# A change to a kernel

A Trainium2 kernel in raw Bass. Each change is traced through the code before it is run; then its result is given, and at the end why.

## The inputs

The reference program's inputs, by name, type and shape:

~~~text
x: float32 [4, 256, 128]
ctx_1024: float32 [4, 256, 128]
mask_BxSxS2_bk1: bool [4, 256, 256]
L0_attn_w_kv_down: float32 [128, 128]
L0_attn_w_kv_up: float32 [128, 2048]
L0_attn_w_q: float32 [128, 1024]
L0_attn_w_out: float32 [1024, 128]
L0_xattn_Wq_c: float32 [128, 128]
L0_xattn_bq_c: float32 [128]
L0_xattn_Wk_s: float32 [128, 128]
L0_xattn_bk_s: float32 [128]
L0_xattn_Wv_s: float32 [128, 128]
L0_xattn_bv_s: float32 [128]
L0_xattn_Wq_s: float32 [128, 128]
L0_xattn_bq_s: float32 [128]
L0_xattn_Wk_c: float32 [128, 128]
L0_xattn_bk_c: float32 [128]
L0_xattn_Wv_c: float32 [128, 128]
L0_xattn_bv_c: float32 [128]
L0_xattn_Wg: float32 [128, 256]
L0_xattn_bg: float32 [128]
L0_ffn_wqkv: float32 [2, 128, 1536]
L0_ffn_q_scale: float32 [2, 64]
L0_ffn_k_scale: float32 [2, 64]
L0_ffn_wo: float32 [2, 512, 128]
L0_ffn_ln_g: float32 [2, 128]
L0_ffn_ln_b: float32 [2, 128]
L0_ffn_w1: float32 [2, 128, 682]
L0_ffn_b1: float32 [2, 682]
L0_ffn_w2: float32 [2, 341, 128]
L0_ffn_b2: float32 [2, 128]
L1_attn_ln_g: float32 [128]
L1_attn_ln_b: float32 [128]
L1_attn_W_in: float32 [512, 128]
L1_attn_conv_w: float32 [256, 4]
L1_attn_conv_b: float32 [256]
L1_attn_W_x: float32 [40, 256]
L1_attn_W_dt: float32 [256, 8]
L1_attn_dt_bias: float32 [256]
L1_attn_A_log: float32 [256, 16]
L1_attn_D: float32 [256]
L1_attn_W_out: float32 [128, 256]
L1_xattn_W_q: float32 [128, 128]
L1_xattn_b_q: float32 [128]
L1_xattn_W_k: float32 [128, 128]
L1_xattn_b_k: float32 [128]
L1_xattn_W_v: float32 [128, 128]
L1_xattn_b_v: float32 [128]
L1_xattn_W_out: float32 [128, 128]
L1_xattn_b_out: float32 [128]
L1_ffn_w1: float32 [512, 128]
L1_ffn_conv_w: float32 [512, 1, 3]
L1_ffn_conv_b: float32 [512]
L1_ffn_w2: float32 [128, 512]
L2_attn_in_proj_weight: float32 [384, 128]
L2_attn_in_proj_bias: float32 [384]
L2_attn_rel_pos_keys: float32 [33, 128]
L2_attn_out_w: float32 [128, 128]
L2_attn_out_b: float32 [128]
L2_xattn_wq: float32 [128, 128]
L2_xattn_bq: float32 [128]
L2_xattn_wk: float32 [128, 128]
L2_xattn_bk: float32 [128]
L2_xattn_wo: float32 [128, 128]
L2_xattn_bo: float32 [128]
L2_ffn_gate_w: float32 [8, 128]
L2_ffn_w_gate: float32 [8, 128, 176]
L2_ffn_w_up: float32 [8, 128, 176]
L2_ffn_w_down: float32 [8, 176, 128]
L2_ffn_sw_gate: float32 [128, 176]
L2_ffn_sw_up: float32 [128, 176]
L2_ffn_sw_down: float32 [176, 128]
L2_ffn_shared_gate_w: float32 [1, 128]
L3_attn_Wq: float32 [128, 128]
L3_attn_Wk: float32 [128, 128]
L3_attn_Wv: float32 [128, 128]
L3_attn_Wo: float32 [128, 128]
L3_attn_slopes: float32 [16]
L3_xattn_Wq: float32 [128, 1024]
L3_xattn_Wk: float32 [128, 1024]
L3_xattn_Wv: float32 [128, 1024]
L3_xattn_Wo: float32 [1024, 128]
L3_xattn_bo: float32 [128]
L3_ffn_shared_up: float32 [512, 128]
L3_ffn_shared_gate: float32 [512, 128]
L3_ffn_shared_down: float32 [128, 512]
L3_ffn_routed_up: float32 [7, 512, 128]
L3_ffn_routed_gate: float32 [7, 512, 128]
L3_ffn_routed_down: float32 [7, 128, 512]
L3_ffn_router_w: float32 [7, 128]
~~~

## The kernel

This version passes the check below. Parts that the changes do not touch are left out, as marked.

~~~python
import numpy as np
import concourse.bass as bass
from concourse import mybir
from contextlib import ExitStack
F32 = mybir.dt.float32
BF16 = mybir.dt.bfloat16
U8 = mybir.dt.uint8
ALU = mybir.AluOpType
ACT = mybir.ActivationFunctionType
AX = mybir.AxisListType
P = 128
B, S = 4, 256
# ... lines 13 to 17 left out
        self.sem, self.before, self.per = sem, before, per
    def at(self, it, k, ahead=0):
        return it * self.per + (self.before + ahead * self.per + k)
# ... lines 21 to 27 left out
        before = self.total[name]
# ... lines 29 to 32 left out
        self.sem, self.totals, self.name = sem, totals, name
        self.before, self.k, self.it, self.loops, self.per = 0, 0, None, 0, 0
    def enter(self, it):
        self.before += self.k
        self.it, self.k = it, 0
# ... lines 38 to 43 left out
        self.it, self.k = None, 0
# ... lines 45 to 55 left out
class Core:
    def __init__(self, ctx, nc, totals):
# ... lines 58 to 80 left out
        self.x_ready = self.sig("x_ready", 2, 1)
# ... lines 82 to 94 left out
class LayerEnd:
    def __init__(self, c, z_ready, last=False, early=False, counted=0):
# ... lines 97 to 105 left out
        if not last:
            self.x_next = c.sig("x_ready", 2, 1)
        c.x_ready = None if last else self.x_next
# ... lines 109 to 168 left out
class Attention:
    H = 16
    def __init__(self, c, D, wq, wk, wv, wo, kv, wlat=None, causal=None, mask=None,
# ... lines 172 to 184 left out
        self.x_ready = c.x_ready
# ... lines 186 to 197 left out
        self.zeros = s("zeros", 1, 1) if D == 64 else None
        self.mask_ready = s("mask_ready", 1) if mask is not None else None
# ... lines 200 to 214 left out
        self.QZ = t(1024, 16, 256)
# ... lines 216 to 251 left out
    def tensor(self, pe):
        c, PS = self.c, self.c.PS
        pe.wait_ge(self.x_ready.sem, self.x_ready.at(0, 2))
# ... lines 255 to 273 left out
        def scores(it, h, prev):
# ... lines 275 to 289 left out
            if h == 0 and self.mask is not None:
                pe.wait_ge(self.mask_ready.sem, self.mask_ready.at(it, 1))
            for col, t, n in self.spans():
                masked = self.causal is not None or self.mask is not None
                ins = pe.matmul(PS[:, h % 2, col:col + n], self.QZ[:, h, t * P:(t + 1) * P], keys[:, 0:n],
# ... lines 295 to 418 left out
        if self.D == 64:
# ... lines 420 to 424 left out
            pe.wait_ge(self.zeros.sem, self.zeros.at(0, 1))
        self.parts(pe, part)
    def scalar(self, a):
        c, PS = self.c, self.c.PS
        a.wait_ge(self.x_ready.sem, self.x_ready.at(0, 2))
# ... lines 430 to 446 left out
        def head_queries(h, inc=1):
            a.activation(self.QZ[:, h, :], PS[:, 5, 0:256], ACT.Identity, bias=self.qb[:, h:h + 1],
# ... lines 449 to 500 left out
    def vector(self, v):
        c, PS = self.c, self.c.PS
        v.wait_ge(self.x_ready.sem, self.x_ready.at(0, 2))
        if self.causal is not None:
            v.tensor_copy(c.CMB[:, :], self.causal)
        if self.D == 8:
# ... lines 507 to 511 left out
            for h in range(8, 16):
                v.tensor_scalar(self.QZ[:, h, :], PS[:, 7, 0:256], self.qm[:, h:h + 1], self.qb[:, h:h + 1],
                                ALU.mult, ALU.add).then_inc(self.q_dve.sem, 1)
        c.dve.link(v, v.memset(self.nm[:, :, :], 0.0))
        def mask(it, d):
            v.tensor_scalar(self.MB, self.mask[:, bass.ds(it * 2 + 2 * d, 2), :], NEG, None, ALU.mult)\
                .then_inc(self.mask_ready.sem, 1)
        def queries(it, d, q, bank):
            v.wait_ge(self.qp_done.sem, self.qp_done.at(it, q + 1, d))
            src = PS[:, bank, 0:256]
            v.tensor_scalar(self.QZ[0:64, 2 * q, :], src[0:64], self.scale, None, ALU.mult)
            v.tensor_scalar(self.QZ[64:128, 2 * q + 1, :], src[64:128], self.scale, None, ALU.mult)\
# ... lines 524 to 611 left out
    def gpsimd(self, g):
        if self.D == 64:
            g.wait_ge(self.x_ready.sem, self.x_ready.at(0, 2))
            g.memset(self.QZ[0:64, 1:16:2, :], 0.0)
            g.memset(self.QZ[64:128, 0:16:2, :], 0.0).then_inc(self.zeros.sem, 1)
# ... lines 617 to 624 left out
class Experts:
    ITERS, TOK, NT = 2, 512, 4
    def __init__(self, c, n_routed, full, rest, wgu, wrest, wdown, wdrest, router, iota, gated, tiny):
# ... lines 628 to 633 left out
        self.x_ready = c.x_ready
# ... lines 635 to 660 left out
    def tensor(self, pe):
        c, PS = self.c, self.c.PS
        pe.wait_ge(self.x_ready.sem, self.x_ready.at(0, 2))
# ... lines 664 to 797 left out
class BitLinear:
    def __init__(self, c, w1, w2, cw, cb):
        self.c, self.w1, self.w2, self.cw, self.cb = c, w1, w2, cw, cb
        self.x_ready = c.x_ready
# ... lines 802 to 911 left out
    def vector(self, v):
# ... lines 913 to 916 left out
        v.wait_ge(self.x_ready.sem, self.x_ready.at(0, 2))
# ... lines 918 to 969 left out
class TwoWay:
    def __init__(self, c, w, bq, bk, bv, wg, nbg):
        self.c, self.w, self.bq, self.bk, self.bv, self.wg, self.nbg = c, w, bq, bk, bv, wg, nbg
        self.x_ready = c.x_ready
# ... lines 974 to 1072 left out
    def scalar(self, a):
        c, PS = self.c, self.c.PS
        a.wait_ge(self.x_ready.sem, self.x_ready.at(0, 2))
# ... lines 1076 to 1109 left out
    def vector(self, v):
# ... lines 1111 to 1114 left out
        v.wait_ge(self.x_ready.sem, self.x_ready.at(0, 2))
# ... lines 1116 to 1175 left out
class BandedAttention(Attention):
    hpc, NC, NPT = 4, 4, 8
    def __init__(self, c, wq, wk, wv, wo, slopes, rel, band, headmask, spare):
# ... lines 1179 to 1181 left out
        self.x_ready = c.x_ready
# ... lines 1183 to 1202 left out
        self.QZ = t(768, 16, 256)
# ... lines 1204 to 1211 left out
    def tensor(self, pe):
# ... lines 1213 to 1225 left out
        def scores(it, h):
# ... lines 1227 to 1230 left out
            for w, (q0, k0) in enumerate(WINDOWS):
                ins = pe.matmul(PS[0:WIN_Q, h % 2, w * P:(w + 1) * P], self.QZ[:, h, q0:q0 + WIN_Q],
# ... lines 1233 to 1289 left out
    def scalar(self, a):
        c, PS = self.c, self.c.PS
        a.wait_ge(self.x_ready.sem, self.x_ready.at(0, 2))
# ... lines 1293 to 1326 left out
    def vector(self, v):
# ... lines 1328 to 1336 left out
        v.wait_ge(self.x_ready.sem, self.x_ready.at(0, 2))
# ... lines 1338 to 1387 left out
    def gpsimd(self, g):
        def pair(h):
            g.tensor_tensor(self.QZ[:, h:h + 2, :], self.QB.unsqueeze(1).to_broadcast([P, 2, 256]),
# ... lines 1391 to 1410 left out
class FourTokenAttention:
    def __init__(self, c, win, bin_, relk, wout, bout):
        self.c, self.win, self.bin, self.relk, self.wout, self.bout = c, win, bin_, relk, wout, bout
        self.x_ready = c.x_ready
# ... lines 1415 to 1436 left out
    def tensor(self, pe):
        c, PS = self.c, self.c.PS
        pe.wait_ge(self.x_ready.sem, self.x_ready.at(0, 2))
# ... lines 1440 to 1528 left out
class Mamba:
    N = 16
    SILU = 11
    def __init__(self, c, g, b, win, cw, cb, wdt_in, wbc, wdt, bdt, alog, Dv, wout, onehot):
# ... lines 1533 to 1535 left out
        self.x_ready = c.x_ready
# ... lines 1537 to 1593 left out
    def tensor(self, pe):
        c, PS = self.c, self.c.PS
        pe.wait_ge(self.x_ready.sem, self.x_ready.at(0, 2))
# ... lines 1597 to 1802 left out
                    v.wait_ge(self.acc_ready.sem, self.acc_ready.at(it, n - 2))
                cc = PS[:, 6 + n % 2, 0:256].unsqueeze(1).to_broadcast([P, 2, 256])
                v.tensor_tensor(two(self.hC[:, n % 3, :]), two(self.h[:, n % 2, :]), cc, ALU.mult)\
                    .then_inc(self.hc_ready.sem, 1)
            for n in range(self.N + 1):
                if n < self.N:
                    scan(n)
                if n >= 1:
                    outputs(n - 1)
                if more and 2 <= n < 10:
                    convolve(it, 1, (n - 2) // 4, (n - 2) % 4)
                if more and n == self.SILU + 3:
                    arguments(it, 1)
            v.wait_ge(self.acc_ready.sem, self.acc_ready.at(it, self.N))
            v.wait_ge(self.sz_ready.sem, self.sz_ready.at(it, 1))
            link(v.tensor_tensor(self.y, two(PS[:, 0, :]), self.yD, ALU.add))
            v.tensor_tensor(self.y, self.y, self.sz, ALU.mult).then_inc(self.yg_ready.sem, 1)
            if more and self.SILU + 3 > self.N:
                arguments(it, 1)
            if more:
                parts(it, 1)
            v.wait_ge(self.y_done.sem, self.y_done.at(it, 1))
            z, x = c.Z[:, bass.ds(it * 2, 2), :], c.X[:, bass.ds(it * 2, 2), :]
            link(v.tensor_tensor(z, two(PS[:, 3, 0:256]), x, ALU.add))
            v.tensor_tensor(z, z, x, ALU.add).then_inc(self.z_ready.sem, 1)
            if more:
                steps_of_time(it, 1)
        for j in range(2):
            for k in range(4):
                convolve(0, 0, j, k)
        arguments(0, 0)
        parts(0, 0)
        steps_of_time(0, 0)
        with v.Fori(0, B - 1) as it:
            c.dve.enter(it)
            batch(it, True)
        c.dve.leave(B - 1)
        batch(B - 1, False)
        v.wait_ge(self.z_ready.sem, self.z_ready.at(B - 1, 1))
    def gpsimd(self, g):
        c = self.c
        with g.Fori(0, B) as it:
            g.wait_ge(self.z_ev.sem, self.z_ev.at(it, 1))
            g.wait_ge(self.yg_ready.sem, self.yg_ready.at(it, 0))
            g.tensor_tensor(self.sz, self.szn, c.one.unsqueeze(1).to_broadcast([P, 2, 256]), ALU.mult)\
                .then_inc(self.sz_ready.sem, 1)
            g.wait_ge(self.dtu_ready.sem, self.dtu_ready.at(it, 1))
            for n in range(self.N):
                g.wait_ge(self.bs_ready.sem, self.bs_ready.at(it, n + 1))
                if n >= 3:
                    g.wait_ge(self.sc_ready.sem, self.sc_ready.at(it, n - 2))
                b = self.bs[:, n % 3, :].unsqueeze(1).to_broadcast([P, 2, 256])
                g.tensor_tensor(two(self.dB[:, n % 3, :]), self.dtu, b, ALU.mult).then_inc(self.db_ready.sem, 1)
def rotary_tables():
    f = np.float32
    half = np.arange(0, 64, 2, dtype=f)
    inv = (f(1.0) / f(10000.0) ** (half / f(64))).astype(f)
    t = np.arange(S, dtype=f)
    fr = t[:, None] * inv[None, :]
    fr = np.concatenate([fr, fr], -1).astype(f)
    base = ((half + f(0.4 * 64)) / f(1.4 * 64)).astype(f)
    power = ((t - S // 2) / f(32.0)).astype(f)
    scale = (base[None, :] ** power[:, None]).astype(f)
    scale = np.concatenate([scale, scale], -1)
    cos, sin = np.cos(fr).astype(f), np.sin(fr).astype(f)
    sin[:, 0:32] *= -1
    return np.stack([cos * scale * 8, sin * scale * 8, cos / scale, sin / scale], 1).astype(f)
def local_masks():
    i, j = np.arange(64)[:, None], np.arange(P)[None, :]
    first = np.where(j <= i, 0.0, NEG)
    later = np.where((j <= i + 64) & (j >= i), 0.0, NEG)
    m = np.stack([first, later, later, later], 1)
    return np.concatenate([m, m], 0).astype(np.float32)
class LocalLayer:
    KEYS = (0, 0, 64, 128)
    HID = (P, P, 85)
    def __init__(self, c, depth, wqkv, qs, ks, wo, lg, lb, w1, b1, w2, w2r, b2, tables, maskb):
        self.c, self.depth = c, depth
        self.wqkv, self.qs, self.ks, self.wo, self.lg, self.lb = wqkv, qs, ks, wo, lg, lb
        self.w1, self.b1, self.w2, self.w2r, self.b2, self.tables, self.maskb = w1, b1, w2, w2r, b2, tables, maskb
# ... lines 1883 to 1888 stand in the diff
        self.ab_done = s("ab_done", 4)
        self.qk_sum = s("qk_sum", 4)
        self.ssq_used = s("ssq_used", 4)
        self.sum_ready = s("sum_ready", 1)
        self.nrm_ready = s("nrm_ready", 1)
        self.inv_ready = s("inv_ready", 1)
        self.qk0_ready = s("qk0_ready", 2)
        self.qk1_ready = s("qk1_ready", 2)
        self.v_ev = s("v_ev", 3)
        self.tr_done = s("tr_done", 4)
        self.tr_ev = s("tr_ev", 4)
        self.s_done = s("s_done", 4)
        self.mx_done = s("mx_done", 4)
        self.e_done = s("e_done", 4)
        self.r_done = s("r_done", 4)
        self.pn_done = s("pn_done", 4)
        self.t_done = s("t_done", 4)
        self.pt_ev = s("pt_ev", 4)
        self.o_done = s("o_done", 4)
        self.o_ev = s("o_ev", 4)
        self.y_done = s("y_done", 1)
        self.x1_ready = s("x1_ready", 1)
        self.x1t_done = s("x1t_done", 1)
        self.h2_ready = s("h2_ready", 1)
        self.h2_done = s("h2_done", 1)
        self.var_ready = s("var_ready", 1)
        self.sd_ready = s("sd_ready", 1)
        self.n_ready = s("n_ready", 1)
        self.n_done = s("n_done", 1)
        self.n_ev = s("n_ev", 1)
        self.ag_done = s("ag_done", 6)
        self.g_ready = s("g_ready", 3)
        self.hid_ready = s("hid_ready", 3)
        self.f_done = s("f_done", 1)
        self.z_ready = s("z_ready" if depth else "x2_ready", 1)
        self.x2t_done = None if depth else s("x2t_done", 1)
        self.out_ready = None if depth else s("out_ready", 1)
        t = c.take
        self.XI, self.XIT = t(0, T, P), t(1024, 1024)
        self.Hs = t(2048, 256)
        self.tab = t(2304, 2, 256)
        self.SQ = t(2816, 512)
        self.ssq = t(3328, 4, 8)
        self.inv = t(3360, 4, 8)
        self.nrm = c.small[:, 96:128].rearrange("p (i h) -> p i h", h=8)
        self.nrt = c.small[:, 128:160].rearrange("p (i h) -> p i h", h=8)
        self.QA = t(3400, 4, 512)
        self.QB = t(5448, 2, 512)
        self.QZ = t(6472, 8, 256)
        self.KT = t(8520, 4, 256)
        self.V = t(9544, 3, 512)
        self.Pr = t(11080, 3, 512)
        self.PT = t(12616, 2, 512)
        self.OT = t(13640, 4, 256)
        self.X1 = t(14664, 2, 128)
        self.H2 = t(14920, 256)
        self.HN = t(15176, 2, 128)
        self.HNT = t(15432, 256)
        self.GE = t(15688, 2, 256)
        self.HD = t(16200, 3, 256)
        self.MBK = t(16968, 256).bitcast(BF16)
        self.nm, self.ss, self.ri = (c.small[:, 16 * i:16 * i + 16].rearrange("p (c w) -> p c w", w=4) for i in range(3))
        self.st, self.mv2, self.sd2, self.rs2 = c.small[:, 64:76], c.small[:, 80:84], c.small[:, 84:86], c.small[:, 86:88]
    def source(self, it, ahead=0):
        c = self.c
        if self.depth == 0:
            return c.X[:, bass.ds(it * 2 + 2 * ahead, 2), :], c.XT
# ... lines 1956 to 1962 stand in the diff
            if i >= 2:
                pe.wait_ge(self.sq_done.sem, self.sq_done.at(it, i - 1, d))
            t, j = divmod(i, 2)
            pe.matmul(PS[:, j, :], self.Hs[:, t * P:(t + 1) * P], self.wqkv[:, j * 512:(j + 1) * 512],
                      start=True, stop=True).then_inc(self.p_done.sem, 1)
        def project_v(it, d, w):
            if w == 2:
                pe.wait_ge(self.v_ev.sem, self.v_ev.at(it, 1, d))
            k0 = 64 * w
            pe.matmul(PS[:, 2 + w % 2, :], self.Hs[:, k0:k0 + P], self.wqkv[:, 1024:1536], start=True, stop=True)\
                .then_inc(self.p_done.sem, 1)
        def turn(it, d, i):
            if i == 0:
                pe.wait_ge(self.v_ev.sem, self.v_ev.at(it, 3, d))
            if i >= 2:
                pe.wait_ge(self.tr_ev.sem, self.tr_ev.at(it, i - 1, d))
            ready = self.qk0_ready if i < 2 else self.qk1_ready
            pe.wait_ge(ready.sem, ready.at(it, i % 2 + 1, d))
            for k in range(4):
                ins = pe.transpose(PS[:, 3 - i % 2, k * P:(k + 1) * P], self.QA[:, i, k * P:(k + 1) * P], c.ident)
            ins.then_inc(self.tr_done.sem, 1)
        def scores(it, k):
            if k == 0:
                pe.wait_ge(self.tr_ev.sem, self.tr_ev.at(it, 4))
            if k >= 2:
                pe.wait_ge(self.e_done.sem, self.e_done.at(it, k - 1))
            pe.matmul(PS[:, k % 2, :], c.IDB[:, :], self.MBK, start=True, stop=False, skip_group_check=True)
            for w in range(4):
                for r in range(2):
                    ins = pe.matmul(PS[64 * r:64 * r + 64, k % 2, w * P:(w + 1) * P],
                                    self.QZ[:, 2 * k + r, w * 64:w * 64 + 64],
                                    self.KT[:, k, self.KEYS[w]:self.KEYS[w] + P],
                                    start=False, stop=True, skip_group_check=True)
            ins.then_inc(self.s_done.sem, 1)
        def transposes(it, k):
            pe.wait_ge(self.pn_done.sem, self.pn_done.at(it, k + 1))
            if k >= 2:
                pe.wait_ge(self.pt_ev.sem, self.pt_ev.at(it, k - 1))
            for w in range(4):
                ins = pe.transpose(PS[:, 2 + k % 2, w * P:(w + 1) * P], self.Pr[:, k % 3, w * P:(w + 1) * P], c.ident)
            ins.then_inc(self.t_done.sem, 1)
        def values(it, k):
            pe.wait_ge(self.pt_ev.sem, self.pt_ev.at(it, k + 1))
            if k == 1 and self.depth:
                pe.wait_ge(self.z_ready.sem, self.z_ready.at(it, 0))
            if k >= 2:
                pe.wait_ge(self.o_ev.sem, self.o_ev.at(it, k - 1))
            for w in range(4):
                ins = pe.matmul(PS[:, 4 + k % 2, w * P:(w + 1) * P], self.V[:, self.KEYS[w] // 64, k * P:(k + 1) * P],
                                self.PT[:, k % 2, w * P:(w + 1) * P], start=True, stop=True)
            ins.then_inc(self.o_done.sem, 1)
        def gate_up(it, f):
            m, at = self.HID[f], f * P
            if f == 2:
                pe.wait_ge(self.hid_ready.sem, self.hid_ready.at(it, 1))
            pe.matmul(PS[0:m, 4 + f % 2, 0:256], self.w1[:, at:at + m], self.HNT, start=True, stop=True)\
                .then_inc(self.ag_done.sem, 1)
            pe.matmul(PS[0:m, 6 + f % 2, 0:256], self.w1[:, 341 + at:341 + at + m], self.HNT, start=True, stop=True)\
                .then_inc(self.ag_done.sem, 1)
        def batch(it, more):
            scores(it, 0)
            scores(it, 1)
            for k in range(4):
                if k + 2 < 4:
                    scores(it, k + 2)
                transposes(it, k)
                if k >= 1:
                    values(it, k - 1)
            if more:
                project(it, 1, 0)
                project(it, 1, 1)
            values(it, 3)
            pe.wait_ge(self.o_ev.sem, self.o_ev.at(it, 4))
            for t in range(2):
                for k in range(4):
                    ins = pe.matmul(PS[:, 6, t * P:(t + 1) * P], self.OT[:, k, t * P:(t + 1) * P], self.wo[:, k, :],
                                    start=(k == 0), stop=(k == 3))
            ins.then_inc(self.y_done.sem, 1)
            if more:
                project_v(it, 1, 0)
                project_v(it, 1, 1)
            pe.wait_ge(self.x1_ready.sem, self.x1_ready.at(it, 1))
            for t in range(2):
                ins = pe.transpose(PS[:, 7, t * P:(t + 1) * P], self.X1[:, t, :], c.ident)
            ins.then_inc(self.x1t_done.sem, 1)
            if more:
                project(it, 1, 2)
            pe.wait_ge(self.h2_ready.sem, self.h2_ready.at(it, 1))
            for t in range(2):
                ins = pe.transpose(PS[:, 6, t * P:(t + 1) * P], self.H2[:, t * P:(t + 1) * P], c.ident)
            ins.then_inc(self.h2_done.sem, 1)
            if more:
                project(it, 1, 3)
                project_v(it, 1, 2)
            pe.wait_ge(self.n_ready.sem, self.n_ready.at(it, 1))
            for t in range(2):
                ins = pe.transpose(PS[:, 7, t * P:(t + 1) * P], self.HN[:, t, :], c.ident)
            ins.then_inc(self.n_done.sem, 1)
            pe.wait_ge(self.n_ev.sem, self.n_ev.at(it, 1))
            gate_up(it, 0)
            gate_up(it, 1)
            if more:
                turn(it, 1, 0)
                turn(it, 1, 1)
            gate_up(it, 2)
            if more:
                turn(it, 1, 2)
                turn(it, 1, 3)
            for f, m in enumerate(self.HID):
                pe.wait_ge(self.hid_ready.sem, self.hid_ready.at(it, max(2, f + 1)))
                w = self.w2[:, f, :] if f < 2 else self.w2r[0:m, :]
                for t in range(2):
                    ins = pe.matmul(PS[:, 5, t * P:(t + 1) * P], self.HD[0:m, f, t * P:(t + 1) * P], w,
                                    start=(f == 0 and t == 0), stop=(f == 2), skip_group_check=True)
            ins.then_inc(self.f_done.sem, 1)
            if self.depth == 0:
                pe.wait_ge(self.z_ready.sem, self.z_ready.at(it, 1))
                for t in range(2):
                    ins = pe.transpose(PS[:, 7, t * P:(t + 1) * P], self.HN[:, t, :], c.ident)
                ins.then_inc(self.x2t_done.sem, 1)
        for i in range(2):
            project(0, 0, i)
        for w in range(2):
            project_v(0, 0, w)
        for i in (2, 3):
            project(0, 0, i)
# ... lines 2089 to 2094 stand in the diff
    def scalar(self, a):
        c, PS = self.c, self.c.PS
        a.wait_ge(self.x_ready.sem, self.x_ready.at(0, 2))
        if self.depth:
            a.wait_ge(self.prev_out.sem, self.prev_out.at(B - 1, 1))
        def shift(it, d):
            _, XT = self.source(it)
            a.activation(self.Hs[64:128, 1:256], XT[64:128, bass.ds(it * S + d * S, S - 1)], ACT.Copy)
            a.activation(self.Hs[0:64, :], XT[0:64, bass.ds(it * S + d * S, S)], ACT.Copy).then_inc(self.h_ready.sem, 1)
        def square(it, d, i):
            a.wait_ge(self.ab_done.sem, self.ab_done.at(it, i + 1, d))
            if i:
                a.wait_ge(self.ssq_used.sem, self.ssq_used.at(it, i, d))
            a.activation(self.SQ, PS[:, i % 2, :], ACT.Square).then_inc(self.sq_done.sem, 1)
        def value(it, d, w):
            a.wait_ge(self.p_done.sem, self.p_done.at(it, (3, 4, 7)[w], d))
            a.activation(self.V[:, w, :], PS[:, 2 + w % 2, :], ACT.Copy).then_inc(self.v_ev.sem, 1)
        def norms(it, d):
            a.wait_ge(self.sum_ready.sem, self.sum_ready.at(it, 1, d))
            a.activation(self.nrm, self.ssq, ACT.Sqrt).then_inc(self.nrm_ready.sem, 1)
        def exps(it, k):
            a.wait_ge(self.mx_done.sem, self.mx_done.at(it, k + 1))
            if k >= 3:
                a.wait_ge(self.t_done.sem, self.t_done.at(it, k - 2))
            for w in range(4):
                s = slice(w * P, (w + 1) * P)
                ins = a.activation(self.Pr[:, k % 3, s], PS[:, k % 2, s], ACT.Exp, bias=self.nm[:, k, w:w + 1],
                                   scale=1.0, accum_out=self.ss[:, k, w:w + 1])
            ins.then_inc(self.e_done.sem, 1)
        def out(it, k):
            a.wait_ge(self.o_done.sem, self.o_done.at(it, k + 1))
            for r in range(2):
                s = slice(64 * r, 64 * r + 64)
                src = PS[s, 4 + k % 2, :].rearrange("p (w q) -> p w q", w=4)[:, :, s]
                ins = a.activation(self.OT[s, k, :].rearrange("p (w q) -> p w q", w=4), src, ACT.Copy)
            ins.then_inc(self.o_ev.sem, 1)
        def batch(it, more):
            exps(it, 0)
            exps(it, 1)
            if more:
                shift(it, 1)
            exps(it, 2)
            exps(it, 3)
            for k in range(4):
                out(it, k)
            if more:
                square(it, 1, 0)
            a.wait_ge(self.x1t_done.sem, self.x1t_done.at(it, 1))
            a.activation(self.H2[64:128, 1:256], PS[64:128, 7, 0:255], ACT.Copy)
            a.activation(self.H2[0:64, :], PS[0:64, 7, 0:256], ACT.Copy).then_inc(self.h2_ready.sem, 1)
            if more:
                value(it, 1, 0)
                value(it, 1, 1)
                square(it, 1, 1)
            a.wait_ge(self.var_ready.sem, self.var_ready.at(it, 1))
            a.activation(self.sd2, self.mv2.rearrange("p (t k) -> p t k", k=2)[:, :, 1], ACT.Sqrt, bias=c.eps, scale=1.0)\
                .then_inc(self.sd_ready.sem, 1)
            if more:
                square(it, 1, 2)
                value(it, 1, 2)
            a.wait_ge(self.n_done.sem, self.n_done.at(it, 1))
            a.activation(self.HNT, PS[:, 7, 0:256], ACT.Identity, bias=self.lb, scale=self.lg).then_inc(self.n_ev.sem, 1)
            if more:
                square(it, 1, 3)
                norms(it, 1)
            for f, m in enumerate(self.HID):
                a.wait_ge(self.ag_done.sem, self.ag_done.at(it, 2 * f + 2))
                if f == 2:
                    a.wait_ge(self.hid_ready.sem, self.hid_ready.at(it, 1))
                a.activation(self.GE[0:m, f % 2, :], PS[0:m, 6 + f % 2, 0:256], ACT.Gelu, bias=self.b1[0:m, 3 + f:4 + f],
                             scale=1.0).then_inc(self.g_ready.sem, 1)
            if self.depth == 0:
                a.wait_ge(self.x2t_done.sem, self.x2t_done.at(it, 1))
                a.activation(self.XIT[:, bass.ds(it * S, S)], PS[:, 7, 0:256], ACT.Copy).then_inc(self.out_ready.sem, 1)
        shift(0, 0)
        square(0, 0, 0)
        value(0, 0, 0)
        value(0, 0, 1)
        for i in range(1, 4):
            square(0, 0, i)
        value(0, 0, 2)
        norms(0, 0)
        with a.Fori(0, B - 1) as it:
            batch(it, True)
        batch(B - 1, False)
    def vector(self, v):
        c, PS = self.c, self.c.PS
        def link(ins):
            c.dve.link(v, ins)
        v.wait_ge(self.x_ready.sem, self.x_ready.at(0, 2))
# ... lines 2185 to 2193 stand in the diff
                sin = self.tables[:, t, 2 * i + 1, :]
                o = self.tab[:, t, i * 128:(i + 1) * 128]
                v.tensor_tensor(o[:, 0:64], cos, sc, ALU.mult)
                v.tensor_tensor(o[:, 64:96], sin[:, 0:32], sc[:, 32:64], ALU.mult)
                v.tensor_tensor(o[:, 96:128], sin[:, 32:64], sc[:, 0:32], ALU.mult)
        link(v.tensor_copy(self.MBK, self.maskb))
        v.memset(self.nm, 0.0).then_inc(self.mask_ready.sem, 1)
        v.wait_ge(self.mask_ready.sem, self.mask_ready.at(0, 1))
        def rotate(it, d, i):
            t, j = divmod(i, 2)
            v.wait_ge(self.p_done.sem, self.p_done.at(it, (1, 2, 5, 6)[i], d))
            if i >= 2:
                v.wait_ge(self.qk_sum.sem, self.qk_sum.at(it, i - 1, d))
            tab = self.tab[:, t, j * 128:(j + 1) * 128]
            q = PS[:, j, :].rearrange("p (h d) -> p h d", h=8)
            qa = self.QA[:, i, :].rearrange("p (h d) -> p h d", h=8)
            qb = self.QB[:, i % 2, :].rearrange("p (h d) -> p h d", h=8)
            def tb(a, b):
                return tab[:, a:b].unsqueeze(1).to_broadcast([P, 8, b - a])
            v.tensor_tensor(qa, q, tb(0, 64), ALU.mult)
            v.tensor_tensor(qb[:, :, 0:32], q[:, :, 32:64], tb(64, 96), ALU.mult)
            v.tensor_tensor(qb[:, :, 32:64], q[:, :, 0:32], tb(96, 128), ALU.mult).then_inc(self.ab_done.sem, 1)
        def sums(it, d, i):
            v.wait_ge(self.sq_done.sem, self.sq_done.at(it, i + 1, d))
            v.tensor_reduce(self.ssq[:, i, :], self.SQ.rearrange("p (h d) -> p h d", h=8), AX.X, ALU.add)\
                .then_inc(self.ssq_used.sem, 1)
            if i == 3:
                v.wait_ge(self.ssq_used.sem, self.ssq_used.at(it, 4, d))
                v.tensor_scalar(self.ssq, self.ssq, 1e-24, None, ALU.max).then_inc(self.sum_ready.sem, 1)
        def inverses(it, d):
            v.wait_ge(self.nrm_ready.sem, self.nrm_ready.at(it, 1, d))
            link(v.reciprocal(self.inv, self.nrm))
            refine(link, v, self.inv, self.ssq, 0.0, self.nrt)
            v.tensor_scalar(self.inv, self.inv, 1.0, None, ALU.mult).then_inc(self.inv_ready.sem, 1)
            v.wait_ge(self.inv_ready.sem, self.inv_ready.at(it, 1, d))
            v.wait_ge(self.qk_sum.sem, self.qk_sum.at(it, 2, d))
            for i in range(2):
                q = self.QA[:, i, :].rearrange("p (h d) -> p h d", h=8)
                v.tensor_tensor(q, q, self.inv[:, i, :].unsqueeze(2).to_broadcast([P, 8, 64]), ALU.mult)\
                    .then_inc(self.qk0_ready.sem, 1)
        def turned(it, d, i):
            v.wait_ge(self.tr_done.sem, self.tr_done.at(it, i + 1, d))
            t, j = divmod(i, 2)
            src = PS[:, 3 - i % 2, :].rearrange("p (k q) -> p k q", k=4)
            if j == 0:
                v.tensor_copy(self.QZ[0:64, 0:8:2, t * P:(t + 1) * P], src[0:64])
                ins = v.tensor_copy(self.QZ[64:128, 1:8:2, t * P:(t + 1) * P], src[64:128])
            else:
                ins = v.tensor_copy(self.KT[:, :, t * P:(t + 1) * P], src)
            ins.then_inc(self.tr_ev.sem, 1)
        def maxima(it, k):
            v.wait_ge(self.s_done.sem, self.s_done.at(it, k + 1))
            v.tensor_reduce(self.nm[:, k, :], PS[:, k % 2, :].rearrange("p (w j) -> p w j", w=4), AX.X, ALU.max,
                            negate=True).then_inc(self.mx_done.sem, 1)
        def reciprocals(it, k):
            v.wait_ge(self.e_done.sem, self.e_done.at(it, k + 1))
            v.reciprocal(self.ri[:, k, :], self.ss[:, k, :]).then_inc(self.r_done.sem, 1)
        def spread(it, k):
            v.wait_ge(self.t_done.sem, self.t_done.at(it, k + 1))
            if k >= 2:
                v.wait_ge(self.o_done.sem, self.o_done.at(it, k - 1))
            v.tensor_copy(self.PT[:, k % 2, :], PS[:, 2 + k % 2, :]).then_inc(self.pt_ev.sem, 1)
        def hidden(it, f):
            m = self.HID[f]
            v.wait_ge(self.g_ready.sem, self.g_ready.at(it, f + 1))
            v.scalar_tensor_tensor(self.HD[0:m, f, :], PS[0:m, 4 + f % 2, 0:256], self.b1[0:m, f:f + 1],
                                   self.GE[0:m, f % 2, :], ALU.add, ALU.mult).then_inc(self.hid_ready.sem, 1)
        def batch(it, more):
            xin, _ = self.source(it)
            maxima(it, 0)
            maxima(it, 1)
            reciprocals(it, 0)
            maxima(it, 2)
            reciprocals(it, 1)
            spread(it, 0)
            maxima(it, 3)
            reciprocals(it, 2)
            spread(it, 1)
            reciprocals(it, 3)
            spread(it, 2)
            spread(it, 3)
            if more:
                rotate(it, 1, 0)
            v.wait_ge(self.y_done.sem, self.y_done.at(it, 1))
            v.tensor_tensor(self.X1, two(PS[:, 6, 0:256]), xin, ALU.add).then_inc(self.x1_ready.sem, 1)
            if more:
                rotate(it, 1, 1)
                sums(it, 1, 0)
            v.wait_ge(self.h2_done.sem, self.h2_done.at(it, 1))
            for t in range(2):
                ins = v.bn_stats(self.st[:, 6 * t:6 * t + 6], PS[:, 6, t * P:(t + 1) * P])
            link(ins)
            v.tensor_tensor(self.X1, self.X1, self.b2.unsqueeze(1).to_broadcast([P, 2, P]), ALU.add)
            for t in range(2):
                ins = v.bn_aggr(self.mv2[:, 2 * t:2 * t + 2], self.st[:, 6 * t:6 * t + 6])
            ins.then_inc(self.var_ready.sem, 1)
            if more:
                sums(it, 1, 1)
                rotate(it, 1, 2)
            v.wait_ge(self.sd_ready.sem, self.sd_ready.at(it, 1))
            link(v.reciprocal(self.rs2, self.sd2))
            refine(link, v, self.rs2, self.mv2.rearrange("p (t k) -> p t k", k=2)[:, :, 1], EPS, c.rt[:, 0:2])
            for t in range(2):
                ins = v.tensor_scalar(self.HN[:, t, :], PS[:, 6, t * P:(t + 1) * P], self.mv2[:, 2 * t:2 * t + 1],
                                      self.rs2[:, t:t + 1], ALU.subtract, ALU.mult)
            ins.then_inc(self.n_ready.sem, 1)
            if more:
                sums(it, 1, 2)
                rotate(it, 1, 3)
                sums(it, 1, 3)
                inverses(it, 1)
            hidden(it, 0)
            hidden(it, 1)
            if more:
                turned(it, 1, 0)
                turned(it, 1, 1)
            hidden(it, 2)
            if more:
                turned(it, 1, 2)
                turned(it, 1, 3)
            v.wait_ge(self.f_done.sem, self.f_done.at(it, 1))
            y = two(PS[:, 5, 0:256])
            if self.depth == 0:
                v.tensor_tensor(self.XI[:, bass.ds(it * 2, 2), :], self.X1, y, ALU.add)
                v.tensor_tensor(self.HN, self.X1, y, ALU.add).then_inc(self.z_ready.sem, 1)
                v.wait_ge(self.x2t_done.sem, self.x2t_done.at(it, 1))
            else:
                link(v.tensor_tensor(self.X1, self.X1, y, ALU.add))
                v.tensor_tensor(c.Z[:, bass.ds(it * 2, 2), :], self.X1, c.X[:, bass.ds(it * 2, 2), :], ALU.add)\
                    .then_inc(self.z_ready.sem, 1)
        rotate(0, 0, 0)
        for i in range(1, 4):
            rotate(0, 0, i)
            sums(0, 0, i - 1)
        sums(0, 0, 3)
        inverses(0, 0)
        for i in range(4):
            turned(0, 0, i)
        with v.Fori(0, B - 1) as it:
            c.dve.enter(it)
            batch(it, True)
        c.dve.leave(B - 1)
        batch(B - 1, False)
        v.wait_ge(self.z_ready.sem, self.z_ready.at(B - 1, 1))
    def gpsimd(self, g):
        def queries_keys(it, d):
            for i in range(4):
                g.wait_ge(self.ab_done.sem, self.ab_done.at(it, i + 1, d))
                g.tensor_tensor(self.QA[:, i, :], self.QA[:, i, :], self.QB[:, i % 2, :], ALU.add)\
                    .then_inc(self.qk_sum.sem, 1)
            g.wait_ge(self.inv_ready.sem, self.inv_ready.at(it, 1, d))
            g.wait_ge(self.qk_sum.sem, self.qk_sum.at(it, 4, d))
            for i in (2, 3):
                q = self.QA[:, i, :].rearrange("p (h d) -> p h d", h=8)
                g.tensor_tensor(q, q, self.inv[:, i, :].unsqueeze(2).to_broadcast([P, 8, 64]), ALU.mult)\
                    .then_inc(self.qk1_ready.sem, 1)
        def probabilities(it):
            for k in range(4):
                g.wait_ge(self.r_done.sem, self.r_done.at(it, k + 1))
# ... lines 2353 to 2358 stand in the diff
            queries_keys(it, 1)
        probabilities(B - 1)
def chunks(w):
    return w.reshape(-1, P, w.shape[-1]).transpose(1, 0, 2)
def head_rows(w):
    out = np.zeros((4, 4, 32, w.shape[-1]), w.dtype)
    out[:, :, 0:8] = w.reshape(4, 4, 8, -1)
    return out.reshape(4, P, -1).transpose(1, 0, 2)
def over(b):
    return np.broadcast_to(b.reshape(1, -1), (P, b.size))
def constants():
    i = np.arange(P)
    f = np.float32
    headmask = (i[:, None] // 8 == np.arange(16)[None, :]).astype(f)
    rel, band = (t.reshape(WIN_Q, -1) for t in window_tables())
    return [("ident", np.eye(P, dtype=f)), ("headmask", headmask),
            ("eps", np.full((P, 1), EPS, f)), ("rel", rel), ("one", np.ones((P, 1), f)),
            ("onehot", (i[:, None] % 32 == np.arange(32)[None, :]).astype(f)), ("band", band),
            ("iota8", np.broadcast_to(np.arange(8, dtype=f), (P, 8)))]
def weights(w):
    i = np.arange(P)
    l0a = [("causal", np.where(i[None, :] <= i[:, None], 0.0, NEG).astype(np.float32)), ("L0a_wlat", w["L0_attn_w_kv_down"]), ("L0a_wkv", w["L0_attn_w_kv_up"]), ("L0a_wq", w["L0_attn_w_q"]),
           ("L0a_wo", chunks(w["L0_attn_w_out"]))]
    l1x = [("L1x_wq", w["L1_xattn_W_q"].T), ("L1x_wk", w["L1_xattn_W_k"].T), ("L1x_wv", w["L1_xattn_W_v"].T),
           ("L1x_wo", head_rows(w["L1_xattn_W_out"].T)), ("L1x_bq", w["L1_xattn_b_q"][:, None]),
           ("L1x_bk", w["L1_xattn_b_k"][:, None]), ("L1x_bv", over(w["L1_xattn_b_v"])),
           ("L1x_bo", over(w["L1_xattn_b_out"]))]
    l2x = [("L2x_wq", w["L2_xattn_wq"].T), ("L2x_wk", w["L2_xattn_wk"].T),
           ("L2x_wo", head_rows(w["L2_xattn_wo"].T)), ("L2x_bq", w["L2_xattn_bq"][:, None]),
           ("L2x_bk", w["L2_xattn_bk"][:, None]), ("L2x_bv", over(w["L2_xattn_bk"])),
           ("L2x_bo", over(w["L2_xattn_bo"]))]
    l3x = [("L3x_wq", w["L3_xattn_Wq"]), ("L3x_wk", w["L3_xattn_Wk"]), ("L3x_wv", w["L3_xattn_Wv"]),
           ("L3x_wo", chunks(w["L3_xattn_Wo"])), ("L3x_bo", over(w["L3_xattn_bo"]))]
    names = ("Wq_c", "Wk_s", "Wv_s", "Wq_s", "Wk_c", "Wv_c")
    l0x = [("L0x_w", np.stack([w["L0_xattn_" + n].T for n in names], 1)),
           ("L0x_bq", np.stack([w["L0_xattn_bq_c"], w["L0_xattn_bq_s"]], 1)),
           ("L0x_bk", np.stack([w["L0_xattn_bk_s"], w["L0_xattn_bk_c"]], 1)),
           ("L0x_bv", np.stack([over(w["L0_xattn_bv_s"]), over(w["L0_xattn_bv_c"])], 1)),
           ("L0x_wg", chunks(w["L0_xattn_Wg"].T)), ("L0x_bg", w["L0_xattn_bg"][:, None])]
    l1f = [("L1f_w1", w["L1_ffn_w1"].T), ("L1f_w2", chunks(w["L1_ffn_w2"].T)),
           ("L1f_cw", chunks(w["L1_ffn_conv_w"][:, 0, :])), ("L1f_cb", chunks(w["L1_ffn_conv_b"][:, None])[:, :, 0])]
    up = np.concatenate([w["L2_ffn_w_up"], w["L2_ffn_sw_up"][None]], 0).transpose(1, 0, 2)
    gate = np.concatenate([w["L2_ffn_w_gate"], w["L2_ffn_sw_gate"][None]], 0).transpose(1, 0, 2)
    down = np.concatenate([w["L2_ffn_w_down"], w["L2_ffn_sw_down"][None]], 0).transpose(1, 0, 2)
    gap = np.zeros((P, up.shape[1], 64 - (up.shape[2] - P)), up.dtype)
    l2f = [("L2f_gu", np.concatenate([gate[:, :, :P], up[:, :, :P]], 2)),
           ("L2f_rest", np.concatenate([gate[:, :, P:], gap, up[:, :, P:]], 2)),
           ("L2f_down", down[:P]), ("L2f_drest", down[P:]),
           ("L2f_router", np.concatenate([w["L2_ffn_gate_w"], w["L2_ffn_shared_gate_w"]], 0).T)]
    up = np.concatenate([w["L3_ffn_routed_up"], w["L3_ffn_shared_up"][None]], 0).transpose(2, 0, 1)
    gate = np.concatenate([w["L3_ffn_routed_gate"], w["L3_ffn_shared_gate"][None]], 0).transpose(2, 0, 1)
    down = np.concatenate([w["L3_ffn_routed_down"], w["L3_ffn_shared_down"][None]], 0)
    n = up.shape[1] * 4
    l3f = [("L3f_gu", np.concatenate([gate.reshape(P, n, P), up.reshape(P, n, P)], 2)),
           ("L3f_down", down.transpose(0, 2, 1).reshape(-1, 4, P, P).transpose(2, 0, 1, 3).reshape(P, n, P))]
    router = np.zeros((P, 8), np.float32)
    router[:, 0:7] = w["L3_ffn_router_w"].T
    l3r = [("L3f_router", router)]
    rel = w["L2_attn_rel_pos_keys"][13:20, 0:8]
    l2a = [("L2a_win", w["L2_attn_in_proj_weight"].T), ("L2a_bin", over(w["L2_attn_in_proj_bias"])),
           ("L2a_rel", np.broadcast_to(np.tile(rel, (1, 16)), (P, 7, P))), ("L2a_wout", w["L2_attn_out_w"].T),
           ("L2a_bout", over(w["L2_attn_out_b"]))]
    wx = w["L1_attn_W_x"].T
    l1a = [("L1a_g", w["L1_attn_ln_g"][:, None]), ("L1a_b", w["L1_attn_ln_b"][:, None]), ("L1a_win", w["L1_attn_W_in"].T),
           ("L1a_cw", chunks(w["L1_attn_conv_w"])), ("L1a_cb", chunks(w["L1_attn_conv_b"][:, None])[:, :, 0]),
           ("L1a_wdti", chunks(wx[:, 0:8])), ("L1a_wbc", chunks(np.tile(wx[:, 8:40], (1, 3)))),
           ("L1a_wdt", w["L1_attn_W_dt"].T), ("L1a_bdt", chunks(w["L1_attn_dt_bias"][:, None])[:, :, 0]),
           ("L1a_alog", chunks(w["L1_attn_A_log"]).reshape(P, 32)), ("L1a_D", chunks(w["L1_attn_D"][:, None])[:, :, 0]),
           ("L1a_wout", chunks(w["L1_attn_W_out"].T))]
    l0f = [("rotary", rotary_tables().reshape(2, P, 4, 64).transpose(1, 0, 2, 3)),
           ("local", local_masks().reshape(P, 512))]
    for d in range(2):
        b1 = np.zeros((2, 384), np.float32)
        b1[:, 0:341] = w["L0_ffn_b1"][d].reshape(2, 341)
        l0f += [(f"L0f{d}_wqkv", w["L0_ffn_wqkv"][d]), (f"L0f{d}_qs", over(w["L0_ffn_q_scale"][d])),
                (f"L0f{d}_ks", over(w["L0_ffn_k_scale"][d])), (f"L0f{d}_wo", chunks(w["L0_ffn_wo"][d])),
                (f"L0f{d}_lg", w["L0_ffn_ln_g"][d][:, None]), (f"L0f{d}_lb", w["L0_ffn_ln_b"][d][:, None]),
                (f"L0f{d}_w1", w["L0_ffn_w1"][d]), (f"L0f{d}_b1", b1.reshape(6, P).T),
                (f"L0f{d}_w2", chunks(w["L0_ffn_w2"][d][0:256])), (f"L0f{d}_w2r", w["L0_ffn_w2"][d][256:341]),
                (f"L0f{d}_b2", over(w["L0_ffn_b2"][d]))]
# ... lines 2439 to 2441 left out
def pack(pieces):
    table, at = {}, 0
# ... lines 2444 to 2447 left out
    out = np.zeros((P, at), np.float32)
# ... lines 2449 to 2452 left out
def build(nc, dram, tables, totals, names):
    with ExitStack() as ctx:
# ... lines 2455 to 2461 left out
        start_x = c.x_ready
# ... lines 2463 to 2473 left out
        c.ident, c.eps, c.one = W("ident"), W("eps"), W("one")
# ... lines 2475 to 2512 left out
        for i, n in enumerate(names):
            if n == "L0f":
# ... lines 2515 to 2518 left out
                s.prev_out = first.out_ready
# ... lines 2520 to 2611 left out
~~~

## The check

Each version is built for the chip and then run in the instruction-level simulator with its race detector on. The run must end, and the outputs must be finite and agree with the reference within bounds. A version can fail by a data race, a semaphore race, a deadlock, NaN or inf, wrong values, a read of memory that it has not written, or a refusal by the build. The simulator fills memory that was never written with NaN and refuses most reads of bytes that still belong to an earlier tile. The race detector takes semaphore waits and drains, with what follows from them, as order. Queue order serves between TensorE's matmuls and transposes, except in the row-tile case below; on another engine it does not order a compute instruction's write after an earlier compute instruction's read, whatever the distance. It also counts as data races, when nothing orders them, two engines on one PSUM bank and 32-partition quadrant, reads included; two matmuls from different row tiles of one tiling mode into one bank and quadrant; and two Pool instructions in which different Q7 cores both read or both write the same 16 partitions, the cores being counted from each operand's start partition. A wait on an engine's compute instruction covers its earlier compute instructions. Most reads of SBUF or PSUM bytes last written under another tensor's name are refused, padding included.

## Change 1, to the kernel above

~~~diff
--- before.py
+++ after.py
@@ -1883,6 +1883,8 @@
         self.x_ready = c.x_ready
         s = c.sig
         self.h_ready = s("h_ready", 1)
+        self.edge_ready = s("edge_ready", 1, 1)
+        self.zeros = s("zeros", 1, 1)
         self.mask_ready = s("mask_ready", 1, 1)
         self.p_done = s("p_done", 7)
         self.sq_done = s("sq_done", 4)
@@ -1956,7 +1958,7 @@
         return self.XI[:, bass.ds(it * 2 + 2 * ahead, 2), :], self.XIT
     def tensor(self, pe):
         c, PS = self.c, self.c.PS
-        pe.wait_ge(self.mask_ready.sem, self.mask_ready.at(0, 1))
+        pe.wait_ge(self.edge_ready.sem, self.edge_ready.at(0, 1))
         def project(it, d, i):
             if i == 0:
                 pe.wait_ge(self.h_ready.sem, self.h_ready.at(it, 1, d))
@@ -2089,6 +2091,8 @@
         project_v(0, 0, 2)
         for i in range(4):
             turn(0, 0, i)
+        pe.wait_ge(self.mask_ready.sem, self.mask_ready.at(0, 1))
+        pe.wait_ge(self.zeros.sem, self.zeros.at(0, 1))
         with pe.Fori(0, B - 1) as it:
             batch(it, True)
         batch(B - 1, False)
@@ -2185,9 +2189,7 @@
         if self.depth:
             v.wait_ge(self.prev_out.sem, self.prev_out.at(B - 1, 1))
         v.memset(self.Hs[64:128, 0:1], 0.0)
-        v.memset(self.H2[64:128, 0:1], 0.0)
-        v.memset(self.QZ[0:64, 1:8:2, :], 0.0)
-        v.memset(self.QZ[64:128, 0:8:2, :], 0.0)
+        v.memset(self.H2[64:128, 0:1], 0.0).then_inc(self.edge_ready.sem, 1)
         for t in range(2):
             for i, sc in enumerate((self.qs, self.ks)):
                 cos = self.tables[:, t, 2 * i, :]
@@ -2353,6 +2355,12 @@
                 p = self.Pr[:, k % 3, :].rearrange("p (w j) -> p w j", w=4)
                 g.tensor_tensor(p, p, self.ri[:, k, :].unsqueeze(2).to_broadcast([P, 4, P]), ALU.mult)\
                     .then_inc(self.pn_done.sem, 1)
+        g.wait_ge(self.x_ready.sem, self.x_ready.at(0, 2))
+        if self.depth:
+            g.wait_ge(self.prev_out.sem, self.prev_out.at(B - 1, 1))
+        g.memset(self.QZ[0:64, 1:8:2, :], 0.0)
+        g.memset(self.QZ[64:128, 0:8:2, :], 0.0).then_inc(self.zeros.sem, 1)
+        g.wait_ge(self.zeros.sem, self.zeros.at(0, 1))
         queries_keys(0, 0)
         with g.Fori(0, B - 1) as it:
             probabilities(it)
~~~

### Trace

1. The hunks, in order.
- Hunk 1: two new semaphores in `LocalLayer`, `edge_ready` and `zeros`, both declared `(name, 1, 1)`.
- Hunk 2: the first TensorE wait moves from `mask_ready` to `edge_ready`.
- Hunk 3: TensorE waits on `mask_ready` and `zeros` after the four prologue `turn` calls, before `Fori`.
- Hunk 4: on VectorE the `H2[64:128, 0:1]` memset increments `edge_ready`; the two `QZ` memsets are removed.
- Hunk 5: GpSimd waits on `x_ready` and, at depth 1, `prev_out`; it memsets `QZ[0:64, 1:8:2, :]` and `QZ[64:128, 0:8:2, :]`, increments `zeros`, and waits on `zeros`.

2. Counts. `mask_ready` has the same `(name, 1, 1)` form, one increment outside any loop, and waits at `.at(0, 1)`, which is `before + 1`. `edge_ready` and `zeros` each get one increment per `LocalLayer` instance, outside loops. `Attention` also declares `s("zeros", 1, 1)` for D == 64, and line 28 reads `before = self.total[name]`, so the count is cumulative by name. The rest of `sig`, and the size of its semaphore supply, are left out.

Can the `zeros` wait be met by another phase's increment? Every increment of `zeros` comes from GpSimd, at the head of its phase's GpSimd code. In depth 0 the increment is followed by `g.wait_ge(self.zeros.sem, self.zeros.at(0, 1))`, so depth 1's increment cannot be issued until it has fired. At depth 1 the memsets sit behind `prev_out.at(B - 1, 1)`, which follows TensorE's depth-0 work and so its `zeros` wait. An `Attention` increment sits behind that layer's `x_ready` wait. Each wait value has one increment that reaches it.

For `edge_ready`, depth 1's increment sits behind VectorE's `prev_out` wait, which follows TensorE's depth-0 wait on it.

3. What did the old first wait, `mask_ready`, give TensorE? It covered everything VectorE did before `v.memset(self.nm, 0.0)`: the `x_ready` and `prev_out` waits, the `Hs` and `H2` edge memsets, the `QZ` zeros, `tab`, `MBK`, `nm`. The new wait covers only the first group: `x_ready`, `prev_out`, `Hs[64:128, 0:1]` (an earlier instruction of the same engine, which the check counts as covered) and `H2[64:128, 0:1]`.

What does TensorE touch before the new waits of hunk 3? `project` reads `Hs` and `wqkv` and writes banks 0 and 1. `project_v` reads `Hs` and writes banks 2 and 3. `turn` reads `QA` and `c.ident` and writes banks 3 and 2. None reads `MBK`, `QZ`, `tab` or `nm`. `Hs` column 0 on partitions 64 to 127 is ordered by `edge_ready`; the rest is written by `shift(0, 0)` and ordered by `h_ready.at(0, 1, 0)`. VectorE's `x_ready` wait still precedes the `edge_ready` increment.

4. PSUM. Can `project(0, 0, 0)`, now earlier, hit bank 0 while a previous phase still reads it? At depth 0 the start lies behind `x_ready`, by way of VectorE and of ScalarE's `h_ready`. At depth 1 it lies behind `prev_out`, the increment on ScalarE's last copy from bank 7, which waits `x2t_done`, which follows `z_ready.at(it, 1)` on VectorE's `HN` write. VectorE's earlier reads of banks 0 to 6, including `y` in bank 5, are covered by that increment. VectorE's instructions between `edge_ready` and `mask_ready` (six groups of `tab` products less two, i.e. four groups of three, the `MBK` copy, the `nm` memset) are SBUF only, so the removed ordering protected no bank.

5. `MBK` and `nm`. `scores` reads `self.MBK` in its first matmul; `pe.wait_ge(self.mask_ready...)` now stands before `Fori`, so trips 0, 1, 2 and the tail `batch(3, False)` all follow it. `nm` is written by `maxima` on VectorE after `v.wait_ge(self.mask_ready...)`, which is unchanged. Did ScalarE rely on `mask_ready` through TensorE? `value` waits `p_done` and writes `V`, at 9544 to 11080, which VectorE's setup does not touch. `square` waits `ab_done`, raised by `rotate` after VectorE's own `mask_ready` wait. `exps` reads `nm` after `mx_done`.

6. The GpSimd memsets against `turned`. `QZ` is `t(6472, 8, 256)`, columns 6472 to 8520; head h occupies 256 columns from 6472 + 256h. GpSimd writes odd heads on partitions 0 to 63 and even heads on 64 to 127. `turned` writes `QZ[0:64, 0:8:2, ...]` and `QZ[64:128, 1:8:2, ...]`, the complementary blocks. Are they ordered as well, in case the strided ranges count as overlapping? `g.wait_ge(self.zeros...)` precedes `queries_keys(0, 0)`, whose adds raise `qk_sum`. `inverses` waits `qk_sum.at(0, 2, 0)` before `turned(0, 0, 0)`. So the zeros complete before the first `turned` write. The first reader, `scores(0, 0)`, follows the TensorE `zeros` wait. Nothing rewrites the zero blocks in later trips, and the name is `self.QZ` for writer and reader alike.

7. The memsets against earlier users of columns 6472 to 8520. At depth 1, depth 0's last `scores(3, 3)` read `QZ` on TensorE before the `x2t_done` transposes; `out_ready` follows `x2t_done`, and GpSimd waits `prev_out.at(B - 1, 1)`. Depth 0's `turned` writes precede those scores through `tr_ev.at(it, 4)`. At depth 0 GpSimd waits `x_ready.at(0, 2)`, the wait under which VectorE did these memsets. VectorE's own earlier instructions: what `x_ready` covers is in the left-out `LayerEnd`; VectorE also writes `Hs`, `tab` and `MBK` straight after the same wait with nothing else printed.

8. Q7 cores. The check counts cores from each operand's start partition, and flags different cores writing the same 16 partitions. Memset 1 writes partitions 0 to 63, memset 2 writes 64 to 127: no partition in common. Memset 2 starts at 64, so its core 0 writes partitions 64 to 79, which core 4 writes in the next `tensor_tensor` on `QA`; `g.wait_ge(self.zeros...)` stands between them. Backwards at depth 1: the previous Pool instruction is the last of `probabilities(B - 1)`, writing `Pr` on all partitions. It raises `pn_done`; TensorE's `transposes(3, 3)` waits `pn_done.at(3, 4)`, and the chain `x2t_done`, `out_ready` brings that to GpSimd's `prev_out` wait. Backwards at depth 0, the earlier phase's Pool work has to be covered by `x_ready`; those lines are left out. The Trainium skill's "GPSIMD Engine Reference" warns that consecutive Pool instructions are no barrier between cores, and both printed neighbours have a semaphore between them.

9. Legality. `QZ` is an SBUF view, the start partitions are 0 and 64, and the same page lists `memset` among GpSimd's operations. No space is added.

10. Deadlock. GpSimd's memsets wait on `x_ready` and `prev_out`, neither of which needs this phase's work; depth 0's GpSimd code ends before depth 1's wait, and `out_ready` needs only depth-0 work. `edge_ready` is raised before VectorE waits on any TensorE signal. `mask_ready` precedes `rotate`, so TensorE's later wait is already met after `turn`.

11. Weighing. No printed line shows an unordered pair, a miscount or a cycle. The riskiest new access is `g.memset(self.QZ[64:128, 0:8:2, :], 0.0)`, with its shifted core mapping; `g.wait_ge(self.zeros...)` closes it forwards and the `prev_out` and `x_ready` waits close it backwards. The remaining risk lies in the unprinted coverage of `x_ready` and the semaphore supply. The forecast is a pass.

Verdict before the run: it passes the check (chance of passing: 85 in 100).

### Result

The version passed the check.

## Why change 1 passed

A near version failed with a data race:

~~~text
RaceCondition: Serialization hazard (Pool instruction with Q7 core 0 writing SBUF partitions 64-79 then Pool instruction with Q7 core 4 writing SBUF partitions 64-79): the earlier instruction is Pool instruction #76 and engine Pool is only synchronized with Pool instructions through #74 when the current instruction issues; two Q7 cores both reading, or both writing, the same 16 SBUF partitions at the same time can corrupt data and hang the Pool engine (seen on trn2 hardware). Make the Pool engine wait for the earlier instruction's completion before it issues the current one.
Earlier instruction:
[cut]
~~~

From that version to this one:

~~~diff
--- before.py
+++ after.py
@@ -2361,4 +2361,5 @@
         g.memset(self.QZ[0:64, 1:8:2, :], 0.0)
         g.memset(self.QZ[64:128, 0:8:2, :], 0.0).then_inc(self.zeros.sem, 1)
+        g.wait_ge(self.zeros.sem, self.zeros.at(0, 1))
         queries_keys(0, 0)
         with g.Fori(0, B - 1) as it:
~~~

The weakest place is the pair of new GpSimd memsets, in particular `g.memset(self.QZ[64:128, 0:8:2, :], 0.0)`. The rule that decides it comes from the message and the check: two Pool instructions in which different Q7 cores write the same 16 partitions must be ordered by a wait or an explicit drain, the cores being counted from each operand's start partition. This memset starts at 64, so core 0 writes partitions 64-79. The adds of `queries_keys` write `self.QA[:, i, :]` from partition 0, so there core 4 writes 64-79. The columns differ, and that does not matter to the rule.

`g.wait_ge(self.zeros.sem, self.zeros.at(0, 1))` holds GpSimd until the memset has completed. The near version lacks only this line, and its message names core 0, then core 4, on partitions 64-79. The earlier instruction, #76, is likely that memset and the later one likely the first add into `QA`; the message does not name them. The add's own wait, `ab_done`, comes from VectorE's `rotate`, which nothing orders after the memsets. The Trainium skill's "GPSIMD Engine Reference" states that back-to-back Pool instructions are no barrier between cores, and the message says the hazard was seen on trn2.

The first memset starts at 0 and shares no partition with the second. TensorE's reads of `QZ` and `MBK` in `scores` follow the `zeros` and `mask_ready` waits before `Fori`.

The trace in hindsight. Step 8 decided it: it gave core 0 and core 4 on partitions 64 to 79 and named the `zeros` wait as the closing line, the pair the near version's message reports. Step 4 is false in "six groups of `tab` products less two": the loops give 2 × 2 = 4 groups of three, 12 products, and no six. Steps 2, 7 and 8 rested on left-out lines: the rest of `sig`, and what `x_ready` covers at depth 0. The pass settles both for the check: the semaphores could be had, and the detector found no unordered earlier user of `QZ` or earlier Pool writer. It settles nothing about the chip.

To carry over. When an instruction whose output starts at a partition other than 0 is moved onto GpSimd, count the Q7 cores from that start partition, take each other Pool instruction, before or after it, that writes the same partitions from another start, even into a different tensor, and check that a GpSimd wait (direct or through a chain of other engines) or an explicit drain covers the earlier of the two before the later one issues.
